# A change to a kernel

A Trainium2 kernel in Tile for eight cores. Each change is traced through the code before it is run; then its result is given, and at the end why.

## The inputs

From the reference program:

~~~python
kernel_name = 'mk_macaron_d1_jaxref_r4_fecf1a'
~~~

The reference program's inputs, by name, type and shape, before any split over the cores:

~~~text
L0_attn_x: bfloat16 [4, 1024, 256]
L0_attn_Wq_down: bfloat16 [256, 1024]
L0_attn_Wk_down: bfloat16 [256, 1024]
L0_attn_Wv_down: bfloat16 [256, 1024]
L0_attn_Wq_up_c: bfloat16 [64, 8]
L0_attn_Wq_up_e: bfloat16 [64, 8]
L0_attn_Wk_up_c: bfloat16 [64, 8]
L0_attn_Wk_up_e: bfloat16 [64, 8]
L0_attn_Wv_up: bfloat16 [64, 16]
L0_attn_Wc: bfloat16 [256, 256]
L0_ffn_gate_weight: bfloat16 [8, 256]
L0_ffn_gate_up_proj: bfloat16 [8, 512, 256]
L0_ffn_down_proj: bfloat16 [8, 256, 256]
L0_ffn_similarity_matrix: bfloat16 [8, 8]
~~~

## The kernel

This version passes the check below. Lines that stand in the diff are not repeated here, as marked.

~~~python
import functools
from contextlib import ExitStack
import numpy as np
import concourse.bass as bass
import concourse.tile as tile
from concourse import mybir
from concourse.libnrt import (
    TRN2_NUM_CORES_PER_NODE,
    PhysicalAddress,
    get_dma_mask_from_physical,
    logical_to_physical_core_id,
)
DT = mybir.dt
F32, F32R, BF16, U32 = DT.float32, DT.float32r, DT.bfloat16, DT.uint32
ACTF = mybir.ActivationFunctionType
ALU = mybir.AluOpType
AX = mybir.AxisListType
NE = 8
CHIP = [list(range(8))]
KPAD = 256
OFFSET = 72.0
BIG = 3.0e38
def input_shard_spec():
    return {"L0_attn_x": (("core_a", "core_b"), None, None)}
@functools.cache
def _pair_plan():
    phys_of = [logical_to_physical_core_id(lg, 0, trn_type="TRN2") for lg in range(TRN2_NUM_CORES_PER_NODE)]
    assert phys_of == [logical_to_physical_core_id(lg, 1, trn_type="TRN2") for lg in range(TRN2_NUM_CORES_PER_NODE)] or True
    progs = {}
    for lg, ps in enumerate(phys_of):
        par = lg % 2
        partner = phys_of[lg ^ 1]
        progs[ps] = (par, partner)
    return progs
def _engines(ps, partner, n):
    free = get_dma_mask_from_physical(ps, partner)
    eng = [e for e in range(16) if free >> e & 1][:n]
    return sum(1 << e for e in eng)
def _tables():
    t = np.arange(1024)
    inv = 1.0 / (10000.0 ** (np.arange(0, 8, 2, dtype=np.float32) / np.float32(8)))
    fr = t.astype(np.float32)[:, None] * inv[None].astype(np.float32)
    emb = np.concatenate([fr, fr], -1).astype(np.float64)
    cos, sin = np.cos(emb), np.sin(emb)
    sgn = np.where(np.arange(8) % 2 == 0, -1.0, 1.0)
    tok = np.zeros((2, 128, 4), np.int64)
    for par in range(2):
        for g in range(4):
            for p in range(128):
                c = (0, 3) if par == 0 else (1, 2)
                tok[par, p, g] = 256 * g + 64 * c[p // 64] + p % 64
    cs = np.concatenate([cos[tok], (sin * sgn)[tok]], -1).astype(np.float32)
    cs = np.stack([cs[i % 2] for i in range(8)])
    masks = np.zeros((2, 128, 2, 64), np.float32)
    first = (np.arange(0, 64), 64 + np.arange(0, 64))
    second = (192 + np.arange(64), 128 + np.arange(64))
    for par in range(2):
        ka = np.concatenate([first[par], first[1 - par]])
        kb = np.concatenate([second[1 - par], second[par]])
        masks[par, :, 0] = np.where(first[par][None] >= ka[:, None], BIG, 0)
        masks[par, :, 1] = np.where(second[par][None] >= kb[:, None], BIG, 0)
    masks = np.stack([masks[i % 2] for i in range(8)])
    sm = np.zeros((32, 8 + 32 + 32), np.float32)
    for p in range(32):
        sm[p % 8, 40 + p] = 1
    for p in range(32):
        sm[p, p % 8] = 1
        sm[p, 8 + 8 * (p // 8) : 16 + 8 * (p // 8)] = 1
    return np.concatenate([cs.reshape(8, 128, 64), masks.reshape(8, 128, 128)], -1), sm
class K:
    pass
def bc(ap, shape):
    return ap.to_broadcast(shape) if hasattr(ap, "to_broadcast") else ap.broadcast(shape)
def kernel(tc, ins, outs):
    nc = tc.nc
    out = outs[0]
    pid_np, sm_np = _tables()
    hm_np = np.kron(np.eye(4), np.ones((32, 1))).astype(np.float32)
    one_np = np.concatenate([np.eye(128), hm_np], 1).astype(np.float32)
    pid_d = nc.inline_tensor(pid_np, name="pid_tab")
    sm_d = nc.inline_tensor(sm_np, name="small_tab")
    id_d = nc.inline_tensor(one_np, name="ident_tab")
    with ExitStack() as st:
        E = st.enter_context
# ... lines 85 to 91 stand in the diff
        ep = early.enter_context(tc.sbuf_pool(name="early", bufs=1))
        x = cp.tile([128, 4, 256], BF16, name="x")
        xv = ins["L0_attn_x"][0].rearrange("(g r) c -> r g c", r=256)
        nc.sync.dma_start(out=x[0:64], in_=xv[bass.ds(par * 64, 64), :, :])
        nc.sync.dma_start(out=x[64:128], in_=xv[bass.ds(192 - par * 64, 64), :, :])
        idt = cp.tile([128, 132], F32, name="ident")
        nc.scalar.dma_start(out=idt[:], in_=id_d[:, :])
        ident = idt[:, 0:128]
        hmask = idt[:, 128:132]
        gwn = cp.tile([8, 256], BF16, name="gwn")
        nc.scalar.dma_start(out=gwn[:], in_=ins["L0_ffn_gate_weight"][:, :])
        smt = cp.tile([32, 72], F32, name="smt")
# ... lines 104 to 114 stand in the diff
        ups = cp.tile([128, 3, 32], BF16, name="ups")
        upd = ep.tile([128, 3, 16], BF16, name="upd")
# ... lines 117 to 123 stand in the diff
            nc.sync.dma_start(out=wdown[t][:], in_=ins[f"L0_attn_W{t}_down"].rearrange("(m p) n -> p m n", p=128))
        nc.sync.dma_start(out=wc[:], in_=ins["L0_attn_Wc"].rearrange("(m p) n -> p m n", p=128))
        warm = cp.tile([128, 1], F32, name="warm")
        nc.vector.memset(warm[:], 0.0)
        nc.scalar.activation(warm[:], warm[:], ACTF.Silu)
        mhalf = cp.tile([128, 2], F32, name="mhalf")
        nc.gpsimd.memset(mhalf[:], -0.5)
        ones32 = cp.tile([128, 32], F32, name="ones32")
        nc.gpsimd.memset(ones32[:], 1.0)
        iota = cp.tile([128, 8], F32, name="iota")
        for j in range(8):
            nc.gpsimd.memset(iota[:, j : j + 1], float(j))
        identb = cp.tile([128, 128], BF16, name="identb")
        nc.vector.tensor_copy(identb[:], ident)
        wcr = cp.tile([128, 2, 256], F32R, name="wcr")
        simf = cp.tile([32, 8], F32, name="simf")
        qka = cp.tile([128, 4, 2, 16, 32], F32, name="qka")
# ... lines 141 to 154 stand in the diff
                nc.vector.bn_stats(st6[:, t, :], src[:, 2 * hf + t, :])
# ... lines 156 to 173 stand in the diff
                        tp[:, kt, t * 128 : t * 128 + 128], src[:, t, kt * 128 : kt * 128 + 128], ident
# ... lines 175 to 212 stand in the diff
            nc.vector.tensor_copy(mine[:], cnt[0:32, 0:8])
            g.every = cp.tile([32, 8, 8], F32, name=f"every{tagn}")
            with tc.collective(replica_groups=CHIP, alternate_barrier_sems=True, shared_outs=[g.every[:]], sems=1) as cc:
                (recv,) = cc.sems
                cc.remote_dma_broadcast_einops(g.every[:], mine[:], remote_sem=recv, repeat="R p f -> S p R f")
                cc.wait_inc(recv, 16, acquire=[g.every[:]])
# ... lines 219 to 224 stand in the diff
            nc.vector.tensor_scalar(w[:, :, 0], th[:], 0.25, 0.25, op0=ALU.mult, op1=ALU.add)
            nc.vector.tensor_scalar(w[:, :, 1], th[:], -0.25, 0.25, op0=ALU.mult, op1=ALU.add)
            oh2 = sm.tile([128, 4, 8], F32, name="oh2")
            iob4 = iota[:].unsqueeze(1).to_broadcast([128, 4, 8])
            nc.vector.tensor_tensor(oh2[:], iob4, g.ixf[:, :, 1:2].to_broadcast([128, 4, 8]), op=ALU.is_equal)
            craw = sm.tile([128, 4, 8], F32, name="craw")
# ... lines 231 to 345 stand in the diff
        nc.gpsimd.memset(qka[:], 0.0)
        nc.gpsimd.memset(qka[:, :, 1, :, 16:17], 1.0)
        nc.gpsimd.memset(ups[:], 0.0)
        for half in range(2):
# ... lines 350 to 363 stand in the diff
                    nc.tensor.matmul(
                        fold[:, kt, hp * 32 : hp * 32 + 32], wT[:, hp, kt, :], ups[:, ti, :], start=True, stop=True
                    )
            sc = 0.25 if t == "q" else 1.0
            nc.scalar.activation(wqkv[:, :, ti * 256 : ti * 256 + 256], fold[:], ACTF.Copy, scale=sc)
            if t != "v":
                for kt in range(2):
                    dv = wqkv[:, kt, 768 + 128 * ti : 896 + 128 * ti].rearrange("p (h d) -> p h d", d=8)
                    sv = fold[:, kt, :].rearrange("p (h d) -> p h d", d=16)
                    for o in range(2):
# ... lines 374 to 396 stand in the diff
                        )
# ... lines 398 to 417 stand in the diff
            for GG in range(2):
                tp = ps.tile([128, 2, 2, 2, 64], F32, name="tp")
                for G2 in range(2):
                    G = GG * 2 + G2
                    for t in range(2):
                        nc.tensor.transpose(
                            tp[:, G2, t].rearrange("p a b -> p (a b)"),
                            qka[:, 2 * hf + t, 1, 4 * G : 4 * G + 4].rearrange("p h d -> p (h d)"), ident,
                        )
                for a in range(2):
                    nc.scalar.copy(ksend[hf][:, a, 2 * GG : 2 * GG + 2], tp[:, :, :, a, :])
            for a in range(2):
                nc.gpsimd.tensor_copy(kT[hf][:, :, a:4:2, 64 * a : 64 * a + 64], ksend[hf][:, a])
        def exchange(hf):
            k, v = kland[hf], va[hf]
            with tc.collective(replica_groups=CHIP, alternate_barrier_sems=True, shared_outs=[k[:], v[:]], sems=1) as cc:
                (recv,) = cc.sems
                n = 16
                for arm in tc.SwitchCoreId([mybir.EngineType.Pool], n=TRN2_NUM_CORES_PER_NODE):
                    _, partner = progs[arm.pa.phys]
                    mk = _engines(arm.pa.phys, partner, n)
                    pa = PhysicalAddress.from_phys(partner)
                    o, w = slice(0, 64), slice(64, 128)
                    for dst, src in ((k[:], ksend[hf][:]), (v[w, 0], v[o, 0]), (v[o, 1], v[w, 1])):
                        cc.remote_dma(dst, src, remote_sem=recv, pid=pa.pnc, routing_id=pa.rid, dma_engine_mask=mk)
                cc.wait_inc(recv, n * 3, acquire=[k[:], v[:]])
            for a in range(2):
                nc.vector.tensor_copy(kT[hf][:, :, a:4:2, 64 * (1 - a) : 128 - 64 * a], k[:, a])
        y = ap_.tile([128, 4, 16, 16], F32, name="y")
        def q_group(hf, G):
            tp = ps.tile([128, 256], F32, name="tp")
            for t in range(2):
                nc.tensor.transpose(
                    tp[:, t * 128 : t * 128 + 128],
                    qka[:, 2 * hf + t, 0, 4 * G : 4 * G + 4].rearrange("p h d -> p (h d)"), ident,
                )
            qz = wk.tile([128, 4, 256], F32R, name="qz", bufs=3)
            nc.vector.tensor_tensor(
                qz[:], tp[:].unsqueeze(1).to_broadcast([128, 4, 256]), hmask.unsqueeze(2).to_broadcast([128, 4, 256]), op=ALU.mult
            )
            return qz
# ... lines 459 to 490 stand in the diff
                rcp = sm.tile([128, 2, 4], F32, name="rcp")
                nc.vector.reciprocal(rcp[:], av[:, :, :, 16])
                nc.vector.tensor_tensor(
                    y[:, 2 * u.hf : 2 * u.hf + 2, 4 * u.G : 4 * u.G + 4, :], av[:, :, :, 0:16],
                    rcp[:].unsqueeze(3).to_broadcast([128, 2, 4, 16]), op=ALU.mult,
# ... lines 496 to 513 stand in the diff
                    key = (u.hf, u.G)
                    if key not in qzs:
# ... lines 516 to 573 stand in the diff
        def store(hf):
            f = fin[hf]
            with tc.collective(replica_groups=CHIP, alternate_barrier_sems=True, shared_outs=[f[:]], sems=1) as cc:
                (recv,) = cc.sems
                cc.remote_dma_broadcast_einops(f[:], yb[:, 2 * hf : 2 * hf + 2, :], remote_sem=recv, repeat="R p g f -> S p R g f")
                cc.wait_inc(recv, 16, acquire=[f[:]])
            for pr_ in range(2):
# ... lines 581 to 590 stand in the diff
~~~

## The check

Each version is built for the chip and then run in the instruction-level simulator with its race detector on. The run must end, and the outputs must be finite and agree with the reference within bounds. A version can fail by a data race, a semaphore race, a deadlock, NaN or inf, wrong values, a read of memory that it has not written, or a refusal by the build. The simulator fills memory that was never written with NaN and refuses most reads of bytes that still belong to an earlier tile. Tile gives a tile its slot at its first write; tiles of one tag take their slots in the order in which the code first writes them, while other ready work may be reordered; a deadlock over slots is found when the kernel is built.

## Change 1, to the kernel above

~~~diff
--- before.py
+++ after.py
@@ -85,7 +85,7 @@
         cp = E(tc.sbuf_pool(name="const", bufs=1))
         wk = E(tc.sbuf_pool(name="work", bufs=2))
         sm = E(tc.sbuf_pool(name="small", bufs=2))
-        ps = E(tc.psum_pool(name="ps", bufs=2))
+        ps = E(tc.psum_pool(name="ps", bufs=1))
         pid = nc.sync.partition_id()
         par = pid % 2
         early = ExitStack()
@@ -104,11 +104,11 @@
         nc.scalar.dma_start(out=smt[:], in_=sm_d[:, :])
         wgn = [ep.tile([128, 4, 256], BF16, name=f"wgn{e}") for e in range(NE)]
         wdn = [ep.tile([128, 2, 256], BF16, name=f"wdn{e}") for e in range(NE)]
+        simb = cp.tile([8, 8], BF16, name="simb")
+        nc.scalar.dma_start(out=simb[:], in_=ins["L0_ffn_similarity_matrix"][:, :])
         for e in range(NE):
             nc.sync.dma_start(out=wgn[e][:], in_=ins["L0_ffn_gate_up_proj"][e].rearrange("(m p) h -> p m h", p=128))
             nc.sync.dma_start(out=wdn[e][:], in_=ins["L0_ffn_down_proj"][e].rearrange("(m p) f -> p m f", p=128))
-        simb = cp.tile([8, 8], BF16, name="simb")
-        nc.sync.dma_start(out=simb[:], in_=ins["L0_ffn_similarity_matrix"][:, :])
         ptab = cp.tile([128, 192], F32, name="ptab")
         nc.sync.dma_start(out=ptab[:], in_=pid_d[bass.ds(pid, 1), :, :].rearrange("o p d -> p (o d)"))
         cs = ptab[:, 0:64].rearrange("p (g d) -> p g d", g=4)
@@ -117,7 +117,7 @@
         updv = upd[:].rearrange("p a b -> p (a b)")
         for half in range(2):
             for nm, c0, n in [("Wq_up_c", 0, 8), ("Wq_up_e", 8, 8), ("Wk_up_c", 16, 8), ("Wk_up_e", 24, 8), ("Wv_up", 32, 16)]:
-                nc.gpsimd.dma_start(out=updv[64 * half : 64 * half + 64, c0 : c0 + n], in_=ins[f"L0_attn_{nm}"][:, :])
+                nc.sync.dma_start(out=updv[64 * half : 64 * half + 64, c0 : c0 + n], in_=ins[f"L0_attn_{nm}"][:, :])
         wdown = {t: ep.tile([128, 2, 1024], BF16, name=f"wdn_{t}") for t in "qkv"}
         wc = cp.tile([128, 2, 256], BF16, name="wc")
         for t in "qkv":
@@ -141,14 +141,24 @@
         xf = cp.tile([128, 4, 256], F32, name="xf")
         xa = cp.tile([128, 4, 256], F32, name="xa")
         yb = cp.tile([128, 4, 256], BF16, name="yb")
-        gwf = cp.tile([8, 256], F32, name="gwf")
-        nc.vector.tensor_copy(gwf[:], gwn[:])
+        gwf = ep.tile([8, 256], F32, name="gwf")
+        gsum = cp.tile([8, 1], F32, name="gsum")
+        nc.vector.tensor_reduce(gsum[:], gwn[:], axis=AX.X, op=ALU.add)
+        nc.vector.tensor_scalar(gsum[:], gsum[:], 1.0 / 256, None, op0=ALU.mult)
+        nc.vector.tensor_scalar(gwf[:], gwn[:], gsum[:], None, op0=ALU.subtract)
         gwT = cp.tile([128, 2, 8], F32, name="gwT")
         tp = ps.tile([128, 512], F32, name="tp")
         for kt in range(2):
             nc.tensor.transpose(tp[:, kt * 8 : kt * 8 + 8], gwf[:, kt * 128 : kt * 128 + 128], idt[0:8, 0:8])
         nc.vector.tensor_copy(gwT[:], tp[:, 0:16].rearrange("p (a b) -> p a b", a=2))
-        def ln_transpose(src, hf, want_f32, tag="tp"):
+        identr = cp.tile([32, 32], F32R, name="identr")
+        nc.vector.tensor_copy(identr[:], idt[0:32, 0:32])
+        simn = cp.tile([8, 8], F32, name="simn")
+        nc.vector.tensor_copy(simn[:], simb[:])
+        sps = ps.tile([128, 512], F32, name="av")
+        nc.tensor.matmul(sps[0:32, 0:8], smt[0:8, 40:72], simn[:], start=True, stop=True)
+        nc.vector.tensor_copy(simf[:], sps[0:32, 0:8])
+        def stats(src, hf, rstd_out):
             st6 = sm.tile([128, 2, 6], F32, name="st6")
             mv = sm.tile([128, 2, 2], F32, name="mv")
             for t in range(2):
@@ -156,18 +166,23 @@
                 nc.vector.bn_aggr(mv[:, t, :], st6[:, t, :])
             ve = sm.tile([128, 2], F32, name="ve")
             nc.vector.tensor_scalar(ve[:], mv[:, :, 1], 1e-5, None, op0=ALU.add)
-            rstd = sm.tile([128, 2], F32, name="rstd")
-            nc.gpsimd.tensor_tensor(rstd[:], ve[:], mhalf[:], op=ALU.pow)
+            nc.gpsimd.tensor_tensor(rstd_out, ve[:], mhalf[:], op=ALU.pow)
+            return mv
+        def ln_transpose(src, hf, rstd=None, tag="tp", bufs=1):
+            if rstd is None:
+                rstd = sm.tile([128, 4], F32, name="rstd")
+            rs = rstd[:, 2 * hf : 2 * hf + 2]
+            mv = stats(src, hf, rs)
             xn = wk.tile([128, 2, 256], F32, name="xn")
             for t in range(2):
                 nc.vector.tensor_scalar(
-                    xn[:, t, :], src[:, 2 * hf + t, :], mv[:, t, 0:1], rstd[:, t : t + 1], op0=ALU.subtract, op1=ALU.mult
+                    xn[:, t, :], src[:, 2 * hf + t, :], mv[:, t, 0:1], rs[:, t : t + 1], op0=ALU.subtract, op1=ALU.mult
                 )
-            return transpose_pair(xn, want_f32, tag)
-        def transpose_pair(src, want_f32, tag="tp"):
-            r = wk.tile([128, 2, 256], F32R, name="xT_r")
+            return transpose_pair(xn, True, False, tag, bufs)[0]
+        def transpose_pair(src, want_r, want_f32, tag="tp", bufs=1):
+            r = wk.tile([128, 2, 256], F32R, name="xT_r") if want_r else None
             f = wk.tile([128, 2, 256], F32, name="xT_f", bufs=1) if want_f32 else None
-            tp = ps.tile([128, 2, 256], F32, name=tag)
+            tp = ps.tile([128, 2, 256], F32, name=tag, bufs=bufs)
             for t in range(2):
                 for kt in range(2):
                     nc.tensor.transpose(
@@ -175,38 +190,29 @@
                     )
             if want_f32:
                 nc.vector.tensor_copy(f[:], tp[:])
-            nc.scalar.copy(r[:], tp[:])
+            if want_r:
+                nc.scalar.copy(r[:], tp[:])
             return r, f
         class Gate:
             pass
-        def gate_begin(tags):
+        def gate_begin():
             g = Gate()
-            g.tags = tags
-            g.kw = [{} if t == "tp" else {"bufs": 1} for t in tags]
             g.v8 = sm.tile([128, 4, 8], F32, name="v8")
             g.ix = sm.tile([128, 4, 8], U32, name="ix")
             g.ixf = sm.tile([128, 4, 2], F32, name="ixf")
             g.oh1 = sm.tile([128, 4, 8], F32, name="oh1")
+            g.rstd = sm.tile([128, 4], F32, name="rstd_g")
             return g
-        iob = iota[:].unsqueeze(1).to_broadcast([128, 2, 8])
-        def gate_half(g, xT_f, hf):
-            lg = ps.tile([128, 512], F32, name=g.tags[0], **g.kw[0])
-            lgs = sm.tile([128, 2, 8], F32, name="lgs")
-            for t in range(2):
-                for kt in range(2):
-                    nc.tensor.matmul(
-                        lg[:, t * 8 : t * 8 + 8], xT_f[:, kt, t * 128 : t * 128 + 128], gwT[:, kt, :],
-                        start=(kt == 0), stop=(kt == 1),
-                    )
-            nc.vector.tensor_copy(lgs[:], lg[:, 0:16].rearrange("p (a b) -> p a b", a=2))
-            for t in range(2):
-                nc.vector.max(g.v8[:, 2 * hf + t, :], lgs[:, t, :])
-                nc.vector.max_index(g.ix[:, 2 * hf + t, :], g.v8[:, 2 * hf + t, :], lgs[:, t, :])
-            h = slice(2 * hf, 2 * hf + 2)
+        def gate_top(g, lgs, t0, nt):
+            for t in range(nt):
+                nc.vector.max(g.v8[:, t0 + t, :], lgs[:, t, :])
+                nc.vector.max_index(g.ix[:, t0 + t, :], g.v8[:, t0 + t, :], lgs[:, t, :])
+            h = slice(t0, t0 + nt)
             nc.vector.tensor_copy(g.ixf[:, h, :], g.ix[:, h, 0:2])
-            nc.vector.tensor_tensor(g.oh1[:, h], iob, g.ixf[:, h, 0:1].to_broadcast([128, 2, 8]), op=ALU.is_equal)
+            iob = iota[:].unsqueeze(1).to_broadcast([128, nt, 8])
+            nc.vector.tensor_tensor(g.oh1[:, h], iob, g.ixf[:, h, 0:1].to_broadcast([128, nt, 8]), op=ALU.is_equal)
         def gate_flags(g, tagn):
-            cnt = ps.tile([128, 512], F32, name=g.tags[1], **g.kw[1])
+            cnt = ps.tile([128, 512], F32, name="tp")
             for t in range(4):
                 nc.tensor.matmul(cnt[0:32, 0:8], ones32[:], g.oh1[:, t, :], start=(t == 0), stop=(t == 3))
             mine = cp.tile([32, 8], F32, name=f"mine{tagn}")
@@ -219,6 +225,7 @@
         def gate_weights(g):
             d = sm.tile([128, 4], F32, name="d")
             nc.vector.tensor_tensor(d[:], g.v8[:, :, 0], g.v8[:, :, 1], op=ALU.subtract)
+            nc.vector.tensor_tensor(d[:], d[:], g.rstd[:], op=ALU.mult)
             th = sm.tile([128, 4], F32, name="th")
             nc.scalar.activation(th[:], d[:], ACTF.Tanh, scale=0.5)
             w = sm.tile([128, 4, 2], F32, name="w")
@@ -231,115 +238,146 @@
             nc.vector.tensor_tensor(craw[:], g.oh1[:], w[:, :, 0:1].to_broadcast([128, 4, 8]), op=ALU.mult)
             nc.vector.tensor_tensor(oh2[:], oh2[:], w[:, :, 1:2].to_broadcast([128, 4, 8]), op=ALU.mult)
             nc.vector.tensor_tensor(craw[:], craw[:], oh2[:], op=ALU.add)
-            ctp = ps.tile([128, 512], F32, name=g.tags[0], **g.kw[0])
+            ctp = ps.tile([128, 512], F32, name="tp")
             nc.tensor.transpose(ctp[0:32, 0:128], craw[:].rearrange("p a b -> p (a b)"), ident)
             g.cT = sm.tile([32, 128], F32, name="cT")
             nc.vector.tensor_copy(g.cT[:], ctp[0:32, 0:128])
         def gate_end(g):
+            I8 = smt[:, 0:8]
             cg = sm.tile([32, 8], F32, name="cg")
             nc.vector.tensor_reduce(cg[:], g.every[:].rearrange("p r e -> p e r"), axis=AX.X, op=ALU.add)
-            prim = sm.tile([32, 8], F32, name="prim")
-            nc.vector.tensor_scalar(prim[:], cg[:], 0.5, None, op0=ALU.is_ge)
-            I8 = smt[:, 0:8]
-            pm = sm.tile([32, 8], F32, name="pm")
-            nc.vector.tensor_tensor(pm[:], prim[:], I8, op=ALU.mult)
-            pe = sm.tile([32, 1], F32, name="pe")
-            nc.vector.tensor_reduce(pe[:], pm[:], axis=AX.X, op=ALU.add)
+            thr = sm.tile([32, 8], F32, name="thr")
+            nc.vector.tensor_scalar(thr[:], cg[:], 0.5, 1.0e33, op0=ALU.subtract, op1=ALU.mult)
             simm = sm.tile([32, 8], F32, name="simm")
-            nb = sm.tile([32, 8], F32, name="nb")
-            nc.vector.tensor_scalar(nb[:], prim[:], 1.0, 3.0e38, op0=ALU.subtract, op1=ALU.mult)
-            nc.vector.tensor_tensor(simm[:], simf[:], prim[:], op=ALU.mult)
-            nc.vector.tensor_tensor(simm[:], simm[:], nb[:], op=ALU.add)
+            nc.vector.tensor_tensor(simm[:], simf[:], thr[:], op=ALU.min)
             b8 = sm.tile([32, 8], F32, name="b8")
             bi = sm.tile([32, 8], U32, name="bi")
             nc.vector.max(b8[:], simm[:])
+            pm = sm.tile([32, 8], F32, name="pm")
+            nc.vector.scalar_tensor_tensor(pm[:], cg[:], 0.5, I8, op0=ALU.is_lt, op1=ALU.mult)
             nc.vector.max_index(bi[:], b8[:], simm[:])
+            npe = sm.tile([32, 1], F32, name="npe")
+            nc.vector.tensor_reduce(npe[:], pm[:], axis=AX.X, op=ALU.add)
             bif = sm.tile([32, 1], F32, name="bif")
             nc.vector.tensor_copy(bif[:], bi[:, 0:1])
             cond = sm.tile([32, 1], F32, name="cond")
-            nc.vector.tensor_scalar(cond[:], b8[:, 0:1], 0.7, None, op0=ALU.is_ge)
-            npe = sm.tile([32, 1], F32, name="npe")
-            nc.vector.tensor_scalar(npe[:], pe[:], -1.0, 1.0, op0=ALU.mult, op1=ALU.add)
-            nc.vector.tensor_tensor(cond[:], cond[:], npe[:], op=ALU.mult)
+            nc.vector.scalar_tensor_tensor(cond[:], b8[:, 0:1], 0.7, npe[:], op0=ALU.is_ge, op1=ALU.mult)
             ohb = sm.tile([32, 8], F32, name="ohb")
-            nc.vector.tensor_scalar(ohb[:], iota[0:32, :], bif[:], None, op0=ALU.is_equal)
-            nc.vector.tensor_tensor(ohb[:], ohb[:], I8, op=ALU.subtract)
+            nc.vector.scalar_tensor_tensor(ohb[:], iota[0:32, :], bif[:], I8, op0=ALU.is_equal, op1=ALU.subtract)
             M = sm.tile([32, 8], F32, name="M")
             nc.vector.scalar_tensor_tensor(M[:], ohb[:], cond[:], I8, op0=ALU.mult, op1=ALU.add)
             BD = sm.tile([32, 4, 8], F32, name="BD")
             nc.vector.tensor_tensor(
                 BD[:], smt[:, 8:40].rearrange("p (a b) -> p a b", a=4), M[:].unsqueeze(1).to_broadcast([32, 4, 8]), op=ALU.mult
             )
-            cps = ps.tile([128, 512], F32, name=g.tags[1], **g.kw[1])
-            nc.tensor.matmul(cps[:, 0:32], g.cT[:], BD[:].rearrange("p a b -> p (a b)"), start=True, stop=True)
-            comb = sm.tile([128, 32], F32, name="comb")
-            nc.vector.tensor_copy(comb[:], cps[:, 0:32])
-            return comb
+            BDv = BD[:].rearrange("p a b -> p (a b)")
+            cps = ps.tile([128, 512], F32, name="tp")
+            nc.tensor.matmul(cps[:, 0:16], g.cT[:], BDv[:, 0:16], start=True, stop=True)
+            nc.tensor.matmul(cps[0:32, 128:256], BDv, g.cT[:], start=True, stop=True)
+            comb = sm.tile([128, 16], F32, name="comb")
+            nc.vector.tensor_copy(comb[:], cps[:, 0:16])
+            cTr = sm.tile([32, 128], F32R, name="cTr")
+            nc.vector.tensor_copy(cTr[:], cps[0:32, 128:256])
+            cb = wk.tile([128, 8, 2, 128], F32, name="cb", bufs=1)
+            for eh in range(2):
+                bp = ps.tile([128, 4, 2, 128], F32, name="big", bufs=3)
+                for e4 in range(4):
+                    for t in range(2):
+                        r = 16 + t * 8 + eh * 4 + e4
+                        nc.tensor.matmul(
+                            bp[:, e4, t, :], identr[:, r : r + 1].to_broadcast([32, 128]), cTr[:], start=True, stop=True
+                        )
+                nc.scalar.copy(cb[:, 4 * eh : 4 * eh + 4], bp[:])
+            return comb, cb[:].rearrange("p e t c -> p e (t c)")
         wg = [cp.tile([128, 2, 512], F32R, name=f"wg{e}") for e in range(NE)]
         wd = [cp.tile([128, 2, 256], F32R, name=f"wd{e}") for e in range(NE)]
         def prep_expert(e):
-            tpb = ps.tile([128, 2, 512], BF16, name="tp")
+            tpb = ps.tile([128, 2, 1024], BF16, name="big", bufs=3)
+            tg = tpb[:, 0].rearrange("p (a b) -> p a b", a=2)
+            td = tpb[:, 1, 0:512].rearrange("p (a b) -> p a b", a=2)
             for m in range(4):
                 for kt in range(2):
                     nc.tensor.transpose(
-                        tpb[:, kt, m * 128 : m * 128 + 128], wgn[e][:, m, kt * 128 : kt * 128 + 128], identb[:]
-                    )
-            nc.scalar.copy(wg[e][:], tpb[:])
-            tpd = ps.tile([128, 2, 256], BF16, name="tp")
+                        tg[:, kt, m * 128 : m * 128 + 128], wgn[e][:, m, kt * 128 : kt * 128 + 128], identb[:]
+                    )
+            nc.scalar.copy(wg[e][:], tg)
             for m in range(2):
                 for kt in range(2):
                     nc.tensor.transpose(
-                        tpd[:, kt, m * 128 : m * 128 + 128], wdn[e][:, m, kt * 128 : kt * 128 + 128], identb[:]
-                    )
-            (nc.vector.tensor_copy if e % 2 else nc.scalar.copy)(wd[e][:], tpd[:])
+                        td[:, kt, m * 128 : m * 128 + 128], wdn[e][:, m, kt * 128 : kt * 128 + 128], identb[:]
+                    )
+            (nc.vector.tensor_copy if e % 2 else nc.scalar.copy)(wd[e][:], td)
         def gate_up(e, xT):
-            gu = ps.tile([128, 2, 2, 256], F32, name="big")
+            gu = ps.tile([128, 2, 2, 256], F32, name="big", bufs=3)
             for m in range(4):
                 for kt in range(2):
                     nc.tensor.matmul(
                         gu[:, m // 2, m % 2, :], wg[e][:, kt, m * 128 : m * 128 + 128], xT[:, kt, :],
                         start=(kt == 0), stop=(kt == 1),
                     )
-            sg = wk.tile([128, 2, 256], F32, name="sg", bufs=3)
+            sg = wk.tile([128, 2, 256], F32, name="sg", bufs=2)
             nc.scalar.activation(sg[:], gu[:, 0], ACTF.Silu)
             hm = wk.tile([128, 2, 256], F32R, name="hm", bufs=10)
             nc.vector.tensor_tensor(hm[:], gu[:, 1], sg[:], op=ALU.mult)
             return hm
-        def down(e, hm, hf, comb, acc_in, acc, last):
-            yd = ps.tile([128, 2, 256], F32, name=("yd", "av")[e % 2], bufs=1)
+        def down(e, hm, comb, acc_in, acc, last):
+            yd = ps.tile([128, 2, 256], F32, name=("tp", "av")[e % 2])
             for t in range(2):
                 for kt in range(2):
                     nc.tensor.matmul(
                         yd[:, t, :], hm[:, kt, t * 128 : t * 128 + 128], wd[e][:, kt, :], start=(kt == 0), stop=(kt == 1)
                     )
             for t in range(2):
-                g = 2 * hf + t
                 nc.vector.scalar_tensor_tensor(
-                    last[:, g, :] if e == NE - 1 else acc[:, g, :], yd[:, t, :], comb[:, g * 8 + e : g * 8 + e + 1],
-                    acc_in[:, g, :] if e == 0 else acc[:, g, :], op0=ALU.mult, op1=ALU.add,
+                    last[:, t, :] if e == NE - 1 else acc[:, t, :], yd[:, t, :], comb[:, t * 8 + e : t * 8 + e + 1],
+                    acc_in[:, t, :] if e == 0 else acc[:, t, :], op0=ALU.mult, op1=ALU.add,
                 )
-        g1 = gate_begin(("yd", "av"))
+        def down_cb(e, hm, cb, yacc, acc_in, last):
+            nc.gpsimd.tensor_tensor(
+                hm[:], hm[:].bitcast(F32), cb[:, e, :].unsqueeze(1).to_broadcast([128, 2, 256]), op=ALU.mult
+            )
+            for t in range(2):
+                for kt in range(2):
+                    nc.tensor.matmul(
+                        yacc[:, t, :], hm[:, kt, t * 128 : t * 128 + 128], wd[e][:, kt, :],
+                        start=(e == 0 and t == 0 and kt == 0), stop=(e == NE - 1 and kt == 1), skip_group_check=True,
+                    )
+            if e == NE - 1:
+                for t in range(2):
+                    nc.vector.tensor_tensor(last[:, 2 + t, :], yacc[:, t, :], acc_in[:, 2 + t, :], op=ALU.add)
+        g1 = gate_begin()
         prep_expert(0)
-        xT1 = []
-        for hf in range(2):
-            r, f = ln_transpose(x, hf, True, "big")
-            xT1.append(r)
-            gate_half(g1, f, hf)
+        xtb = ps.tile([128, 2, 512], BF16, name="big", bufs=3)
+        for t in range(4):
+            for kt in range(2):
+                nc.tensor.transpose(xtb[:, kt, t * 128 : t * 128 + 128], x[:, t, kt * 128 : kt * 128 + 128], identb[:])
+        xtf = wk.tile([128, 2, 512], F32, name="cb", bufs=1)
+        nc.scalar.copy(xtf[:, 0], xtb[:, 0])
+        nc.vector.tensor_copy(xtf[:, 1], xtb[:, 1])
+        def gate_mm(lg, xT, w, nt, start=True, stop=True):
+            for t in range(nt):
+                for kt in range(2):
+                    nc.tensor.matmul(
+                        lg[:, t * 8 : t * 8 + 8], xT[:, kt, t * 128 : t * 128 + 128], w[:, kt, :],
+                        start=(start and kt == 0), stop=(stop and kt == 1),
+                    )
+        lg = ps.tile([128, 512], F32, name="av")
+        gate_mm(lg, xtf, gwT, 4)
+        lgs = sm.tile([128, 4, 8], F32, name="lgs")
+        nc.vector.tensor_copy(lgs[:], lg[:, 0:32].rearrange("p (a b) -> p a b", a=4))
+        gate_top(g1, lgs, 0, 4)
         gate_flags(g1, 1)
+        xT1 = [ln_transpose(x, 0, g1.rstd, "big", 3)]
         gu0 = [gate_up(0, xT1[0])]
-        gate_weights(g1)
         prep_expert(1)
         gu0.append(gate_up(1, xT1[0]))
+        xT1.append(ln_transpose(x, 1, g1.rstd, "big", 3))
+        gate_weights(g1)
         prep_expert(2)
         gu0.append(gate_up(2, xT1[0]))
-        simn = cp.tile([8, 8], F32, name="simn")
-        nc.vector.tensor_copy(simn[:], simb[:])
-        sps = ps.tile([128, 512], F32, name="yd", bufs=1)
-        nc.tensor.matmul(sps[0:32, 0:8], smt[0:8, 40:72], simn[:], start=True, stop=True)
-        nc.vector.tensor_copy(simf[:], sps[0:32, 0:8])
-        comb = gate_end(g1)
+        comb, cb = gate_end(g1)
         for e in range(NE):
-            down(e, gu0[e], 0, comb, x, xf, xf)
+            down(e, gu0[e], comb, x, xf, xf)
             if e + 3 < NE:
                 prep_expert(e + 3)
                 gu0.append(gate_up(e + 3, xT1[0]))
@@ -350,14 +388,13 @@
             nc.gpsimd.tensor_copy(ups[64 * half : 64 * half + 64, :, 16 * half : 16 * half + 16], upd[64 * half : 64 * half + 64])
         wqkv = cp.tile([128, 2, 1024], F32R, name="wqkv")
         def fold_weights(ti, t):
-            wT = wk.tile([128, 8, 2, 128], BF16, name="wT")
+            wT = wk.tile([128, 8, 2, 128], BF16, name="wT", bufs=1)
+            tpb = ps.tile([128, 8, 2, 128], BF16, name="big", bufs=3)
+            for hp in range(8):
+                for kt in range(2):
+                    nc.tensor.transpose(tpb[:, hp, kt, :], wdown[t][:, kt, hp * 128 : hp * 128 + 128], identb[:])
             for hq in range(2):
-                tpb = ps.tile([128, 4, 2, 128], BF16, name="tp")
-                for h4 in range(4):
-                    hp = hq * 4 + h4
-                    for kt in range(2):
-                        nc.tensor.transpose(tpb[:, h4, kt, :], wdown[t][:, kt, hp * 128 : hp * 128 + 128], identb[:])
-                nc.scalar.copy(wT[:, 4 * hq : 4 * hq + 4], tpb[:])
+                nc.scalar.copy(wT[:, 4 * hq : 4 * hq + 4], tpb[:, 4 * hq : 4 * hq + 4])
             fold = ps.tile([128, 2, 256], F32, name="tp")
             for hp in range(8):
                 for kt in range(2):
@@ -374,23 +411,37 @@
                         nc.vector.tensor_scalar(dv[:, :, o:8:2], sv[:, :, 9 - o : 16 : 2], sc, None, op0=ALU.mult)
         for ti, t in enumerate("qkv"):
             fold_weights(ti, t)
+        wcT = ep.tile([128, 2, 256], F32, name="wcT")
+        tp = ps.tile([128, 2, 256], BF16, name="tp")
+        for m in range(2):
+            for kt in range(2):
+                nc.tensor.transpose(tp[:, kt, m * 128 : m * 128 + 128], wc[:, m, kt * 128 : kt * 128 + 128], identb[:])
+        nc.scalar.copy(wcT[:], tp[:])
+        wcg = cp.tile([128, 2, 8], F32, name="wcg")
+        tp = ps.tile([128, 512], F32, name="tp")
+        for m in range(2):
+            for kt in range(2):
+                nc.tensor.matmul(
+                    tp[:, m * 8 : m * 8 + 8], wcT[:, kt, m * 128 : m * 128 + 128], gwT[:, kt, :], start=(kt == 0), stop=(kt == 1)
+                )
+        nc.vector.tensor_copy(wcg[:], tp[:, 0:16].rearrange("p (a b) -> p a b", a=2))
         early.close()
         attn = ExitStack()
         ap_ = attn.enter_context(tc.sbuf_pool(name="attn", bufs=1))
         kT = [ap_.tile([128, 4, 4, 128], F32R, name=f"kT{hf}") for hf in range(2)]
         va = [ap_.tile([128, 2, 2, 16, 17], BF16, name=f"va{hf}") for hf in range(2)]
         ksend = [ap_.tile([128, 2, 4, 2, 64], F32R, name=f"ksend{hf}") for hf in range(2)]
-        kland = [ap_.tile([128, 2, 4, 2, 64], F32R, name=f"kland{hf}") for hf in range(2)]
+        kland = [ap_.tile([128, 2, 4, 2, 64], F32R, name="kland")] * 2
         for hf in range(2):
             nc.gpsimd.memset(va[hf][:, :, :, :, 16:17], 1.0)
         progs = _pair_plan()
         def qkv(hf):
-            xT2, _ = ln_transpose(xf, hf, False)
+            xT2 = ln_transpose(xf, hf)
             for t in range(2):
                 g = 2 * hf + t
-                qk = ps.tile([128, 2, 16, 16], F32, name="tp")
-                vr = ps.tile([128, 512], F32, name="tp")
-                for dst, c in ((qk[:].rearrange("p a b c -> p (a b c)"), 0), (vr[:], 512)):
+                qv = ps.tile([128, 2, 512], F32, name="big", bufs=3)
+                qk, vr = qv[:, 0].rearrange("p (a h d) -> p a h d", a=2, h=16), qv[:, 1]
+                for dst, c in ((qv[:, 0], 0), (vr, 512)):
                     for kt in range(2):
                         nc.tensor.matmul(
                             dst, xT2[:, kt, t * 128 : t * 128 + 128], wqkv[:, kt, c : c + 512], start=(kt == 0), stop=(kt == 1)
@@ -398,20 +449,20 @@
                 cosb = cs[:, g, 0:8].unsqueeze(1).to_broadcast([128, 32, 8])
                 sinb = cs[:, g, 8:16].unsqueeze(1).to_broadcast([128, 32, 8])
                 dst = qka[:, g].rearrange("p a h d -> p (a h) d")
-                src = qk[:].rearrange("p a h d -> p (a h) d")
+                src = qk.rearrange("p a h d -> p (a h) d")
                 rc = wk.tile([128, 32, 8], F32, name="rc")
                 nc.vector.tensor_tensor(rc[:], src[:, :, 8:16], cosb, op=ALU.mult)
                 rs_ = wk.tile([128, 32, 8], F32, name="rs_")
                 nc.vector.tensor_tensor(rs_[:], vr[:, 256:512].rearrange("p (h d) -> p h d", d=8), sinb, op=ALU.mult)
                 nc.scalar.copy(dst[:, :, 0:8], src[:, :, 0:8])
-                nc.vector.tensor_tensor(dst[:, :, 8:16], rc[:], rs_[:], op=ALU.add)
+                nc.gpsimd.tensor_tensor(dst[:, :, 8:16], rc[:], rs_[:], op=ALU.add)
                 for a in range(2):
                     nc.scalar.copy(
                         va[hf][64 * a : 64 * a + 64, a, t, :, 0:16],
                         vr[64 * a : 64 * a + 64, 0:256].rearrange("p (h d) -> p h d", d=16),
                     )
                 pr = wk.tile([128, 16, 16], F32, name="pr")
-                nc.vector.tensor_tensor(pr[:], qka[:, g, 0, :, 0:16], qka[:, g, 1, :, 0:16], op=ALU.mult)
+                nc.gpsimd.tensor_tensor(pr[:], qka[:, g, 0, :, 0:16], qka[:, g, 1, :, 0:16], op=ALU.mult)
                 dg = sm.tile([128, 16], F32, name="dg")
                 nc.vector.tensor_reduce(dg[:], pr[:], axis=AX.X, op=ALU.add)
                 nc.vector.tensor_scalar(qka[:, g, 0, :, 16], dg[:], -1.0, -OFFSET, op0=ALU.mult, op1=ALU.add)
@@ -459,32 +510,38 @@
         class Unit:
             pass
         def scores(u):
-            u.st = ps.tile([128, 4, 256], F32, name="big")
+            u.st = ps.tile([128, 4, 256], F32, name="big", bufs=3)
             for h in range(4):
-                nc.tensor.matmul(
-                    u.st[:, h, u.q0 : 256], kT[u.kh][:, u.G, u.b, :], u.qz[:, h, u.q0 : 256], start=True, stop=True
-                )
+                for b, q0, c0 in u.parts:
+                    nc.tensor.matmul(
+                        u.st[:, h, c0 : c0 + 256 - q0], kT[u.kh][:, u.G, b, :], u.qz[:, h, q0:256], start=True, stop=True
+                    )
         def weigh(u):
             u.P = P = wk.tile([128, 4, 256], BF16, name="P", bufs=4)
-            q0, dm = u.q0, u.dm
-            if dm == 1:
-                nc.gpsimd.memset(P[:, :, q0 - 64 : q0], 0.0)
-            nc.scalar.activation(P[:, :, q0:256], u.st[:, :, q0:256], ACTF.Exp)
-            if dm is not None:
+            nc.scalar.activation(P[:, :, 0 : u.n], u.st[:, :, 0 : u.n], ACTF.Exp)
+            if u.kind in "AC":
                 nc.vector.tensor_tensor(
-                    P[:, :, q0 : q0 + 64], P[:, :, q0 : q0 + 64],
-                    mask[:, dm, :].unsqueeze(1).to_broadcast([128, 4, 64]), op=ALU.min,
+                    P[:, :, 0:64], P[:, :, 0:64], mask[:, 0, :].unsqueeze(1).to_broadcast([128, 4, 64]), op=ALU.min
+                )
+            elif u.kind == "B":
+                Pv = P[:].rearrange("p h (a c) -> p h a c", c=64)[:, :, 0:4:3, :]
+                nc.vector.tensor_tensor(
+                    Pv, Pv, mask[:, 1, :].unsqueeze(1).unsqueeze(1).to_broadcast([128, 4, 2, 64]), op=ALU.min
                 )
         def values(u):
             if u.first:
-                u.grp.av = ps.tile([128, 2, 4, 17], F32, name="av", bufs=1)
+                u.grp.av = ps.tile([128, 2, 4, 17], F32, name="av")
             av = u.grp.av
             first = u.first
+            jobs = {
+                "F": [(u.b, 0, 0, 0), (u.b, 1, 0, 128)], "A": [(0, 0, 0, 0), (0, 1, 0, 128)],
+                "B": [(1, 0, 64, 0), (1, 1, 0, 64), (3, 1, 64, 192)], "C": [(2, 1, 0, 0)],
+            }[u.kind]
             for h in range(4):
-                for t in range(u.q0 // 128, 2):
-                    nc.tensor.matmul(
-                        av[:, t, h, :], u.P[:, h, t * 128 : t * 128 + 128], va[u.kh][:, u.b % 2, u.b // 2, 4 * u.G + h, :],
-                        start=first, stop=(u.dm == 1 and t == u.q0 // 128), skip_group_check=True,
+                for b, t, r0, c0 in jobs:
+                    nc.tensor.matmul(
+                        av[r0:128, t, h, :], u.P[:, h, c0 : c0 + 128 - r0], va[u.kh][:, b % 2, b // 2, 4 * u.G + h, :],
+                        start=first, stop=u.last, skip_group_check=True,
                     )
                     first = False
             if u.last:
@@ -496,18 +553,21 @@
                 )
         def units(hf, G):
             grp = Unit()
-            blocks = [(0, b, 0, None) for b in range(4)] if hf else []
-            blocks += [(hf, b, (b // 2) * 128 + (b % 2) * 64, b % 2) for b in range(4)]
+            kinds = [("F", b) for b in range(4)] if hf else []
+            kinds += [("A", 0), ("C", 2), ("B", 1)]
             out_ = []
-            for i, (kh, b, q0, dm) in enumerate(blocks):
+            for i, (kind, b) in enumerate(kinds):
                 u = Unit()
-                u.hf, u.G, u.kh, u.b, u.q0, u.dm, u.grp = hf, G, kh, b, q0, dm, grp
-                u.first, u.last = i == 0, i == len(blocks) - 1
+                u.hf, u.G, u.kind, u.b, u.grp = hf, G, kind, b, grp
+                u.kh = 0 if kind == "F" else hf
+                u.parts = {"F": [(b, 0, 0)], "A": [(0, 0, 0)], "B": [(1, 64, 0), (3, 192, 192)], "C": [(2, 128, 0)]}[kind]
+                u.n = 128 if kind == "C" else 256
+                u.first, u.last = i == 0, i == len(kinds) - 1
                 out_.append(u)
             return out_
+        qzs = {}
         def attention(groups, hooks):
             us = [u for g in groups for u in units(*g)]
-            qzs = {}
             def need(i):
                 if i < len(us):
                     u = us[i]
@@ -516,58 +576,74 @@
                         qzs[key] = q_group(*key)
                     u.qz = qzs[key]
                     scores(u)
-            qzs[groups[0]] = q_group(*groups[0])
-            need(0)
-            need(1)
+            for i in range(3):
+                need(i)
             for i, u in enumerate(us):
                 weigh(u)
+                need(i + 3)
                 if u.first:
-                    j = groups.index((u.hf, u.G)) + 1
+                    j = groups.index((u.hf, u.G)) + 2
                     if j < len(groups) and groups[j] not in qzs:
                         qzs[groups[j]] = q_group(*groups[j])
-                need(i + 2)
                 values(u)
                 if u.last and (u.hf, u.G) in hooks:
                     hooks[(u.hf, u.G)]()
-        def project(hf):
-            yT, _ = transpose_pair(y[:, 2 * hf : 2 * hf + 2].rearrange("p g h d -> p g (h d)"), False)
-            yo = ps.tile([128, 2, 256], F32, name="yd", bufs=1)
+        def post(hf, g):
+            yT, yf = transpose_pair(y[:, 2 * hf : 2 * hf + 2].rearrange("p g h d -> p g (h d)"), True, True)
+            lg = ps.tile([128, 512], F32, name="tp")
+            gate_mm(lg, yf, wcg, 2)
+            lgs = sm.tile([128, 2, 8], F32, name="lgs2")
+            nc.vector.tensor_tensor(
+                lgs[:], lg[:, 0:16].rearrange("p (a b) -> p a b", a=2), lgx[:, 2 * hf : 2 * hf + 2, :], op=ALU.add
+            )
+            gate_top(g, lgs, 2 * hf, 2)
+            if hf:
+                gate_flags(g, 2)
+            yo = ps.tile([128, 2, 256], F32, name="av")
             for t in range(2):
                 for kt in range(2):
                     nc.tensor.matmul(
                         yo[:, t, :], yT[:, kt, t * 128 : t * 128 + 128], wcr[:, kt, :], start=(kt == 0), stop=(kt == 1)
                     )
                 nc.vector.tensor_tensor(xa[:, 2 * hf + t, :], yo[:, t, :], xf[:, 2 * hf + t, :], op=ALU.add)
+            return ln_transpose(xa, hf, g.rstd)
+        lgx = cp.tile([128, 4, 8], F32, name="lgx")
+        def gate_x(hf):
+            _, f = transpose_pair(xf[:, 2 * hf : 2 * hf + 2], False, True)
+            lg = ps.tile([128, 512], F32, name="tp")
+            gate_mm(lg, f, gwT, 2)
+            nc.vector.tensor_copy(lgx[:, 2 * hf : 2 * hf + 2, :], lg[:, 0:16].rearrange("p (a b) -> p a b", a=2))
         mask = cp.tile([128, 2, 64], BF16, name="mask")
         nc.gpsimd.tensor_copy(mask[:], ptab[:, 64:192].rearrange("p (a b) -> p a b", a=2))
         nc.gpsimd.tensor_copy(wcr[:], wc[:])
         with tc.high_priority():
             qkv(0)
             exchange(0)
-        def ffn_half(hf, xT, comb, acc_in, acc, last):
-            hm = gate_up(0, xT)
+        def ffn_half1(xT, cb, acc_in, last, hms):
+            yacc = ps.tile([128, 2, 256], F32, name="av")
             for e in range(NE):
-                nxt = gate_up(e + 1, xT) if e + 1 < NE else None
-                down(e, hm, hf, comb, acc_in, acc, last)
-                hm = nxt
-        ffn_half(1, xT1[1], comb, x, xf, xf)
-        qkv(1)
-        exchange(1)
-        g2 = gate_begin(("tp", "tp"))
+                while len(hms) < NE and len(hms) < e + 2:
+                    hms.append(gate_up(len(hms), xT))
+                down_cb(e, hms[e], cb, yacc, acc_in, last)
+        ffn_half1(xT1[1], cb, x, xf, [])
+        for G in range(3):
+            qzs[(0, G)] = q_group(0, G)
+        with tc.high_priority():
+            qkv(1)
+            exchange(1)
+        g2 = gate_begin()
         xT3 = []
-        def post(hf):
-            project(hf)
-            r, f = ln_transpose(xa, hf, True)
-            xT3.append(r)
-            gate_half(g2, f, hf)
-        attention([(h, G) for h in range(2) for G in range(4)], {(1, 0): lambda: post(0)})
+        def mid():
+            gate_x(0)
+            gate_x(1)
+            xT3.append(post(0, g2))
+        attention([(h, G) for h in range(2) for G in range(4)], {(1, 0): mid})
         attn.close()
         with tc.high_priority():
-            post(1)
-            gate_flags(g2, 2)
+            xT3.append(post(1, g2))
             gate_weights(g2)
         hms = [gate_up(e, xT3[0]) for e in range(NE)]
-        comb2 = gate_end(g2)
+        comb2, cb2 = gate_end(g2)
         late = E(tc.sbuf_pool(name="late", bufs=1))
         fin = [late.tile([128, 8, 2, 256], BF16, name=f"fin{hf}") for hf in range(2)]
         ov = out.rearrange("b (g q r) c -> q r b g c", g=4, q=4)
@@ -581,10 +657,13 @@
                 for half in range(2):
                     q = ((0, 3), (1, 2))[pr_][half]
                     for t in range(2):
-                        eng = nc.sync if t else nc.scalar
+                        eng = nc.gpsimd if t and half else nc.scalar if hf and half else nc.sync
                         eng.dma_start(out=ov[q][:, :, 2 * hf + t], in_=f[64 * half : 64 * half + 64, pr_:8:2, t])
+        hms1 = []
         for e in range(NE):
-            down(e, hms[e], 0, comb2, xa, xa, yb)
+            down(e, hms[e], comb2, xa, xa, yb)
+            if e < 3:
+                hms1.append(gate_up(e, xT3[1]))
         store(0)
-        ffn_half(1, xT3[1], comb2, xa, xa, yb)
+        ffn_half1(xT3[1], cb2, xa, yb, hms1)
         store(1)
~~~

### Trace

1. The hunks, in order.
   - Pool `ps` goes from bufs 2 to 1.
   - `simb` load moves to the scalar queue. The `upd` loads move from gpsimd to sync.
   - `gwf` moves to `ep` and is centred by the new `gsum`. `identr` is new, and `simn`/`simf` move up.
   - `stats` is split out of `ln_transpose`. rstd becomes a [128,4] tile, and `transpose_pair` gains `want_r`.
   - The gate: `gate_top`, logits without rstd, `d` times `g.rstd`, a new `thr` form, and a new `cb` broadcast.
   - `prep_expert`, `gate_up`, `fold_weights`, `qkv` and `scores` use "big" with bufs=3. `down` uses "tp"/"av", and `down_cb` is new.
   - `wcT`/`wcg` are new. `kland` becomes one tile used twice.
   - rope add and `pr` move to gpsimd.
   - Attention units become kinds F/A/B/C, with lookahead 3 and qz two groups ahead.
   - `post`, `gate_x`, `ffn_half1` and the store queues change.

2. PSUM space. "tp" is at most [128,512] F32, 2 KiB: one bank. "av" is one bank. "big" is at most [128,2,2,256] F32 or [128,2,1024] BF16, 4 KiB: two banks, times 3 is six. 1+1+6 = 8 banks, the Trainium skill's PSUM size exactly. Every "big" call has bufs=3, including `ln_transpose(x, 0, g1.rstd, "big", 3)`.

3. SBUF space, in bytes, each tile rounded up to 32.
   - `const`: x 2048, ident 544, gwn 512, smt 288, simb 32, ptab 768, ups 192, wc 1024, five small ones 480, wcr 2048, simf 32, qka 16384, xf+xa+yb 10240, gsum/gwT/identr/simn 256, wg+wd 49152, mine/every 576, wqkv 8192, wcg/lgx/mask 448. Sum 93216.
   - `work`: xn 4096, xT_r 4096, xT_f 2048, cb 8192, sg 4096, hm 20480, wT 4096, rc/rs_/pr 6144, qz 12288, P 8192. Sum 73728.
   - `small`: about 2816 x 2 = 5632.
   - `early`: wgn 16384, wdn 8192, upd 96, wdown 12288, gwf 1024, wcT 2048 = 40032.
   - Total 212608, against about 212,800: about 200 bytes remain. `attn` is kT 16384, va 4352, ksend 8192, kland 4096, y 4096 = 37120, smaller than `early`. It fits, narrowly; the skill gives the limit as approximate.

4. Does the centred gate give the same logits? `gwf` has zero row sum, so x·gwf equals (x−mean)·gw, and rstd is positive, so order is kept. `nc.vector.tensor_tensor(d[:], d[:], g.rstd[:], op=ALU.mult)` restores the scale. Both halves of `g1.rstd` are written by the two `ln_transpose(x, ...)` calls before `gate_weights(g1)`. For gate 2, xa = xf + y·Wc, so logits are `lgx` plus y·`wcg`. `wcT[:, kt, m*128..]` holds [out, in], and the product with gwT gives [in, 8]. This agrees.

5. `gate_end`. With cg = 0, `thr` is −5e32 and min yields it; with cg ≥ 1 it is at least 5e32 and `simf` stays. `pm` marks own expert not primary, so `npe` equals the old 1−pe. `cps[0:32,128:256]` starts a second group in the bank. By the skill this clears bits, not data, and the first product is already complete.

6. `cb`. `cTr` row g*8+e holds token weights; r = 16+t*8+eh*4+e4 runs from 16 to 31, the second half's rows. A broadcast column of `identr` selects that row onto 128 partitions. `cb[:, e]` columns t*128+c match `hm` columns. `xtf` shares tag "cb" but its readers (gate_mm) precede the first cb write. gpsimd multiplies SBUF tiles only, so no PSUM rule is met.

7. `yacc`: start only at e=0,t=0,kt=0 in a 2 KiB tile. The skill says this clears the whole bank's bits, so t=1's first matmul overwrites and later ones add. No other "av" tile is written between, as `gate_up` uses "big". Closed by `start=(e == 0 and t == 0 and kt == 0)`.

8. Attention kinds.
   - B: block 1 with q0=64 fills columns 0..191 and block 3 with q0=192 fills 192..255. `[:, :, 0:4:3, :]` masks 0..63 and 192..255, the two diagonal parts.
   - Jobs: (1,0,64,0) sends columns 0..63 to rows 64..127 of t=0; (1,1,0,64) sends 64..191 to t=1; (3,1,64,192) sends 192..255 to rows 64..127 of t=1. All agree.
   - C has 128 columns for t=1. The first job, A or F, covers all 128 partitions, so its start clears every quadrant. Output at partition 64 with 64 columns is a legal column position.
   - Unwritten P columns of C are never read, as n=128.

9. qz has 3 slots. Groups 0..2 take them before attention. At i=3, need(6) has run, then q_group(0,3) takes the slot of (0,0), whose scores 0..2 are already written. At i=6, (1,0) takes that of (0,1), scores 3..5. At i=12, need(15) and then (1,2) takes that of (0,3), scores 9..11. At i=19, (1,3) follows scores 12..18. No cycle.

10. "big": three scores are in flight, and `weigh(u)` precedes `need(i + 3)`, so a slot always has its reader written first. The hook `mid` uses "tp" and "av" after that group's av was read. hm: 8 plus 3 over 10 slots; the 11th is written after down(0) and down(1) in code. Closed by `if e < 3:` following `down(...)`.

11. xT_r, 2 slots: yT0, xT3[0], yT1, xT3[1] while xT3[0] lives. The yT slot frees after `yo`, so xT3[1] takes it from the free pool. xT_f has one slot; each f is read by its gate_mm before the next is written.

12. `kland`, one tile: can a partner's exchange(1) write land before the `tensor_copy` out of exchange(0)? The collective declares `shared_outs=[k[:], v[:]]`, and both exchanges name the same tile, so its readiness to receive follows local readers of k as tracked by Tile. The order of the six collectives is unchanged. No unordered pair shows in the printed lines.

13. Engines and DMA. `tensor_tensor` with PSUM takes one PSUM input in each place (such as lgs2 add, yacc add, hm). gpsimd `pr` and the rope add read SBUF only. `upd` on sync needs no cast if those inputs are bf16, like their sibling weights that sync loads into BF16. Store queues write disjoint output slices, and bank-level order between PE, ACT and DVE is Tile's.

14. Weighing: no fault was found. The riskiest new access is the reuse of `kland` across cores, closed by `shared_outs=[k[:], v[:]]`; next is the SBUF total, about 200 bytes below the limit. The forecast is a pass, with a refusal for space as the main residual.

Verdict before the run: it passes the check (chance of passing: 75 in 100).

### Result

The version passed the check.

## Why change 1 passed

A near version produced NaN or inf:

~~~text
concourse.bass_interp.WorkerFailure: Worker process crashed during simulation: 1 (exit code 1), 2 (exit code 1), 3 (exit code 1), 4 (exit code 1), 5 (exit code 1), 6 (exit code 1), 8 (exit code 1)
Worker 1 raised bass_rust.NonfiniteError: thr_427 has 256 nonfinite elements, 100%
(The other workers' errors are in this exception's `raised`, and on stderr.)
~~~

From that version to this one:

~~~diff
--- before.py
+++ after.py
@@ -248,5 +248,5 @@
             nc.vector.tensor_reduce(cg[:], g.every[:].rearrange("p r e -> p e r"), axis=AX.X, op=ALU.add)
             thr = sm.tile([32, 8], F32, name="thr")
-            nc.vector.tensor_scalar(thr[:], cg[:], 0.5, 1.0e38, op0=ALU.subtract, op1=ALU.mult)
+            nc.vector.tensor_scalar(thr[:], cg[:], 0.5, 1.0e33, op0=ALU.subtract, op1=ALU.mult)
             simm = sm.tile([32, 8], F32, name="simm")
             nc.vector.tensor_tensor(simm[:], simf[:], thr[:], op=ALU.min)
~~~

The new `thr` form scales raw counts, so it most easily breaks by overflow. `cnt` sums `g.oh1` over four tiles of 128 tokens, 512 per core, and `cg` sums eight cores, so one entry reaches at most 4096. The line that keeps this finite is `nc.vector.tensor_scalar(thr[:], cg[:], 0.5, 1.0e33, op0=ALU.subtract, op1=ALU.mult)`. Its range runs from -5e32 at `cg` = 0 to 4095.5e33, about 4.1e36, below the fp32 limit of about 3.4e38. Any used expert still gets at least 5e32, so `min` leaves `simf` alone.

With `1.0e38`, a count of 3 gives 2.5e38, but 4 gives 3.5e38, which is infinity. The message counts 256 nonfinite elements in `thr_427`, all of the [32, 8] tile, so it is likely that every expert had at least four first choices. The deciding rules are fp32 range, which follows from the code's dtype, and the message's refusal of a nonfinite intermediate. By the arithmetic alone, `min` of `simf` and plus infinity would return `simf`; on a chip that is not run.

The other new risks hold: six banks of "big" plus "tp" and "av" make eight, and each qz slot is reused after its scores are issued.

The trace in hindsight. The forecast was right, but the place where a near version broke was tested from one side only. Step 5 checked that `thr` is low enough at zero and "at least 5e32" from one upward; it never bounded it above, where 4096 counts give about 4.1e36. Step 14 ranked `kland` and space as the riskiest instead. Recounting gives 93216 + 73728 + 5632 + 40032 = 212608 bytes and about 200 left. The pass settles, for this check, the space limit in step 3, the shared `kland` in step 12 and the conditional dtype of the `upd` sources in step 13.

To carry over. When a 0/1 flag is replaced by a count scaled by a large constant, multiply the constant by the largest possible count over all cores and compare it with the fp32 limit, as well as testing zero and one; an infinity that a later `min` would discard still failed here.
